# A change to a kernel

A Trainium2 kernel in raw Bass. Each change is traced through the code before it is run; then its result is given, and at the end why.

## The inputs

From the reference program:

~~~python
kernel_name = 'mk_adaln_ffn_d4_seqx_r4_2f38bd'
~~~

The reference program's inputs, by name, type and shape:

~~~text
x: float32 [32, 64, 1024]
cond_128: float32 [32, 128]
fside_S_0: float32 [64]
L0_cond_W0: float32 [128, 128]
L0_cond_b0: float32 [128]
L0_cond_W1: float32 [128, 128]
L0_cond_b1: float32 [128]
L0_cond_W2: float32 [128, 8]
L0_cond_b2: float32 [8]
L0_cond_weight: float32 [8, 64, 64, 1]
L0_cond_bias_k: float32 [8, 64]
L0_ffn_route_w: float32 [8, 1024]
L0_ffn_A: float32 [8, 16, 1024]
L0_ffn_Bw: float32 [8, 1024, 16]
L1_cond_weight: float32 [64, 16, 9]
L1_cond_c_weight: float32 [64, 128]
L1_ffn_weight: float32 [1024, 1024]
L1_ffn_bias: float32 [1024]
L2_cond_weight: float32 [64, 16, 9]
L2_cond_c_weight: float32 [64, 128]
L2_ffn_base_w: float32 [1024, 1024]
L2_ffn_base_b: float32 [1024]
L2_ffn_A: float32 [64, 1024]
L2_ffn_B: float32 [16, 1024, 64]
L2_ffn_router_w: float32 [16, 1024]
L3_cond_W0: float32 [128, 128]
L3_cond_b0: float32 [128]
L3_cond_W1: float32 [128, 128]
L3_cond_b1: float32 [128]
L3_cond_W2: float32 [128, 8]
L3_cond_b2: float32 [8]
L3_cond_weight: float32 [8, 64, 64, 1]
L3_cond_bias_k: float32 [8, 64]
L3_ffn_gate_w: float32 [1024, 8]
L3_ffn_up_w: float32 [1024, 2048]
L3_ffn_down_w: float32 [2048, 1024]
L3_ffn_fc1_w: float32 [1024, 512]
L3_ffn_fc2_w: float32 [512, 1024]
L3_ffn_expert_w: float32 [512, 512]
L3_ffn_ln_gamma: float32 [1024]
L3_ffn_ln_beta: float32 [1024]
~~~

## The kernel

This version passes the check below. Parts that the changes do not touch are left out, as marked.

~~~python
from contextlib import ExitStack
import concourse.bass as bass
from concourse import mybir
F32 = mybir.dt.float32
F32R = mybir.dt.float32r
ALU = mybir.AluOpType
ACT = mybir.ActivationFunctionType
AX = mybir.AxisListType
P = 128
BATCH, CH, D = 32, 64, 1024
NT = BATCH * CH // P
KC = D // P
HALF = D // 2
# ... lines 14 to 17 left out
GI = CH // GROUPS
# ... lines 19 to 38 left out
LAST = 224096
def slot(n):
    return 165824 + 4 * D * n
# ... lines 42 to 45 left out
def place(nc, origin, name, at, shape, dt=F32):
# ... lines 47 to 50 left out
class Scope:
# ... lines 52 to 55 left out
    def split(self, name, shape):
        return self.sb(name + "_hi", shape, F32R), self.sb(name + "_lo", shape, F32R)
# ... lines 58 to 62 left out
    def sems(self, names):
        return [self.semaphore(n) for n in names.split()]
    def slot_sems(self, name, slots=2):
        return [self.semaphore(f"{name}{i}") for i in range(slots)]
# ... lines 67 to 101 left out
    at = split_small(dve, order, at + 3, both, n, high, low)
# ... lines 103 to 131 left out
    def at(name, address, shape, dt=F32):
        return place(nc, UPPER, name, address, shape, dt)
# ... lines 134 to 152 left out
def phase_first(nc, K, A, SC):
    with ExitStack() as ctx:
        s_ = Scope(nc, ctx)
        buf = first_buffers(nc)
        pack, rows, agg, bk, h0, h1, lg, ex, att, m2, z, rz, attT, ctx12, bias3, scb, den, quo, scb127, tmp, xT, hp, h, wh, whT, small = [
# ... lines 158 to 172 left out
        po = s_.banks("po", 2)
# ... lines 174 to 181 left out
        stored_ctx, stored_bias, stored_agg, kept, mats_loaded = K["setup_stored"]
# ... lines 183 to 459 left out
        def _(dve):
# ... lines 461 to 520 left out
            for s in range(NT + LAG0):
# ... lines 522 to 555 left out
                if 0 <= s - 1 < NT:
                    slot = x[:, s - 1, :]
# ... lines 558 to 563 left out
def conv_windows(pe, out, taps, x, xs, b):
    rows = out.rearrange("k (p c) -> k p c", p=KC)
    for g in range(GROUPS):
        cols = rows[:, :, g * GI:(g + 1) * GI]
# ... lines 568 to 570 left out
def load_windows(sp, dram, t, dst, sem, parts=range(KC)):
# ... lines 572 to 574 left out
def shift_windows(act, xs, x, sem):
    act.copy(xs[0:CH, :, 0:P - 1], x[0:CH, :, 1:P]).then_inc(sem, 1)
    act.copy(xs[CH:P, :, 1:P], x[CH:P, :, 0:P - 1]).then_inc(sem, 1)
# ... lines 578 to 611 left out
    names["g_out"] = s_.sb("latent_out", [P, 2, NLAT * P])
# ... lines 613 to 622 left out
    names["cols"] = [s_.sb(n, [P, KC]) for n in ("col_max", "col_keep", "col_shift")]
# ... lines 624 to 629 left out
def phase_l1(nc, K, A, SC, s_, buf, ahead):
# ... lines 631 to 637 left out
    x1_loaded, x2_stored, y2_stored = [s_.slot_sems(n) for n in ("l1_x1_loaded", "x2_stored", "y2_stored")]
    X_loaded = s_.slot_sems("X2_loaded", 3)
    (bias_loaded, base_loaded, kept, mag_made, peaked, turned, quoted, spread, scaled, rounded, z_hi, z_lo, f_mm, xb, x2_part, x2_made,
     Xs_made, conv_done, y2_made, base_rounded, base_rest, g_mm, g_out) = s_.sems(
# ... lines 642 to 679 left out
    def sync(sp):
        sp.dma_start(bias[:], A["L1_ffn_bias"].partition_broadcast(P)).then_inc(bias_loaded, 16)
        sp.wait_ge(g_mm, 4)
# ... lines 683 to 710 left out
    def gpsimd(pool):
# ... lines 712 to 714 left out
        for s in range(NT):
# ... lines 716 to 720 left out
            if 0 <= k < KC:
                pool.wait_ge(base_rounded, k + 1)
                pool.wait_ge(z_lo, KC + k + 1)
                pool.tensor_tensor(base_lo[:, k, :], stage[:], base_hi[:, k, :].bitcast(F32), ALU.subtract).then_inc(base_rest, 1)
    def scalar(act):
        def high(t):
# ... lines 727 to 729 left out
            act.copy(z[t][0][:], y[:, t, :, :]).then_inc(z_hi, 1)
# ... lines 731 to 738 left out
        def latent_out(n):
            act.wait_ge(g_mm, n + 1)
            if n >= 2:
                act.wait_ge(g_stored[n % 2], 16 * (n // 2))
            act.copy(gout[:, n % 2, :], pg[n % 2][:]).then_inc(g_out, 1)
            act.wait_ge(g_out, n + 1)
# ... lines 745 to 757 left out
        for s in range(NT):
# ... lines 759 to 783 left out
            if 0 <= k < KC:
                act.wait_ge(base_loaded, 16 * (k + 1))
                act.wait_ge(z_lo, k + 1)
                act.copy(base_hi[:, k, :], stage[:]).then_inc(base_rounded, 1)
# ... lines 788 to 796 left out
    def vector(dve):
# ... lines 798 to 830 left out
        def round_(t0, n):
            dve.wait_ge(scaled, t0 + n)
            for p in range(KC):
                part = y[:, t0:t0 + n, p, :]
                dve.tensor_scalar(part, part, shift[:, p:p + 1], shift[:, p:p + 1], ALU.add, ALU.subtract).then_inc(rounded, 1)
        def low(t):
# ... lines 837 to 840 left out
            dve.tensor_tensor(z[t][1][:], y[:, t, :, :], z[t][0][:].bitcast(F32), ALU.subtract).then_inc(z_lo, 1)
        def add(t, h):
            half = slice(h * HALF, (h + 1) * HALF)
            if h == 0:
                dve.wait_ge(xb, t + 1)
                if t == 1:
                    dve.wait_ge(g_mm, 6)
# ... lines 848 to 920 left out
    def tensor(pe):
# ... lines 922 to 944 left out
        def latent(a, b):
            for unit in range(a, b):
                n, l = unit // NLAT, unit % NLAT
                k = LATENT[n]
                chunk, at = [(K["fcA"], 0), (K["fcB"], 4), (K["fcC"], 6)][0 if k < 4 else 1 if k < 6 else 2]
                if unit == 0:
                    pe.wait_ge(K["fc_loaded"], 16 * 4)
                if l == 0 and n >= 2:
                    pe.wait_ge(g_out, n - 1)
                last = pe.matmul(pg[n % 2][:], chunk[:, l, (k - at) * P:(k - at + 1) * P], K["exp"][:, l, :],
                                 start=l == 0, stop=l == NLAT - 1)
                if l == NLAT - 1:
                    last.then_inc(g_mm, 1)
# ... lines 958 to 962 left out
        for s in range(NT):
# ... lines 964 to 990 left out
            if s > LAG:
                if s == LAG + 1:
                    pe.wait_ge(g_out, KC)
# ... lines 994 to 1002 left out
def l2_buffers(nc, s_):
    def at(name, address, shape, dt=F32):
        return place(nc, UPPER, name, address, shape, dt)
# ... lines 1006 to 1031 left out
    assert free <= slot(13), free
    names["compare"] = at("route_compare", slot(9) + 8 * NT * RW, [P, 48, E2])
    names["prod"] = at("route_prod", slot(9) + 8 * NT * RW + 4 * NT * E2, [P, 2, NT, E2])
# ... lines 1035 to 1039 left out
    assert free <= LAST, free
    names["expert_of"], names["ids"] = at("expert_of", 223168, [P, 48], I32), at("pair_ids", 223360, [P, 48], I32)
    names["half_tmp"] = at("l2_B_half", slot(13), [P, D], F32R)
    names["rT"] = [both(f"pair_rT{i}", (LAST, TABLES)[i], [P, HALF], 4 * HALF) for i in range(2)]
    names["eo"] = [at(f"expert_out{i}", slot(9 + i), [P, D]) for i in range(4)]
# ... lines 1045 to 1052 stand in the diff
def l3_low_buffers(nc):
    names, free = {}, LOWER
    names["dn"], names["hid"] = [[], []], []
    for v in range(2):
        for i in range(2):
            names["dn"][v].append([place(nc, LOWER, f"down{v}{i}_{part}", free + 4 * D * n, [P, D], F32R)
                                   for n, part in enumerate(("hi", "lo"))])
            free += 8 * D
    for v in range(2):
        names["hid"].append([place(nc, LOWER, f"hid{v}_{part}", free + 8 * D * n, [P, 2, NT // 2 * P], F32R)
                             for n, part in enumerate(("hi", "lo"))])
        free += 16 * D
    return names
def l3_buffers(nc, s_):
    def at(name, address, shape, dt=F32):
        return place(nc, UPPER, name, address, shape, dt)
    names = {}
    names["up"] = [[at(f"up{i}_{part}", address + 4 * D * n, [P, D], F32R) for n, part in enumerate(("hi", "lo"))]
                   for i, address in enumerate((149440, slot(2)))]
    names["raw"] = [at("raw0", 157632, [P, D]), at("raw1", slot(4), [P, D])]
    names["scratch"] = at("scratch", TABLES, [P, D])
    names["x3b"], names["act_f"] = at("l3_x3b", slot(0), [P, 2, D]), at("hidden", slot(5), [P, 2, HALF])
    names["acc"] = at("acc", slot(6), [P, NT // 2, D])
# ... lines 1076 to 1084 left out
    names["pu"] = s_.ctx.enter_context(nc.psum_tensor("pu", [P, 4 * HALF], F32))
    names["pd"] = [s_.banks(f"pd{v}_", 2) for v in range(2)]
    return names
# ... lines 1088 to 1095 stand in the diff
    base = K["l2_base"]
    mats_src = SC["mats"][1].rearrange("(t b) (i o) -> t b i o", b=2, i=CH)
    bias3_rows = SC["bias3"].rearrange("b o -> (b o)")
    ranks = tr[1]
    po = [po[0:2], po[2:4]]
    out_banks = [ea, po[1]]
    py = [ea, tr]
    R1A, R1B, R2A = 15, 23, 36
    mats_loaded, bias3_loaded, d_loaded, y3_stored, y_ready, y_loaded = [s_.slot_sems(n) for n in (
        "mats3_loaded bias3_loaded delta_loaded y3_stored y_ready l2_y_loaded").split()]
    x3_loaded, x3b_stored, eo_stored = s_.slot_sems("l2_x3_loaded", 4), s_.slot_sems("x3b_stored", 4), s_.slot_sems("expert_stored", 4)
    G_loaded, B_loaded = s_.slot_sems("pair_loaded", 3), s_.slot_sems("l2_B_loaded", 4)
    (war_loaded, tables_step, blank_stored, r_mm, routed_out, y2_hi, y2_lo, base_mm, x3p_made, bias_zeroed, bias_loaded, bias_hi, bias_lo,
# ... lines 1109 to 1117 stand in the diff
        return min(4, NEXP - 4 * g)
    def load_war(act):
        act.dma_start(war[:], A["l2_war"]).then_inc(war_loaded, 16)
    def load_first_y2(act):
        for c in range(2):
            act.dma_start(y2[:, chunk(c)], tile_of(SC["y2T"], 0)[:, chunk(c)]).then_inc(y_loaded[c], 16)
    def first_y2_high(act):
        for c in range(2):
            act.wait_ge(y_loaded[c], 16)
            act.copy(y2s[0][:, chunk(c)], y2[:, chunk(c)]).then_inc(y2_hi, 1)
    def first_y2_low(pool):
        for c in range(2):
            pool.wait_ge(y2_hi, c + 1)
            pool.tensor_tensor(y2s[1][:, chunk(c)], y2[:, chunk(c)], y2s[0][:, chunk(c)].bitcast(F32), ALU.subtract).then_inc(y2_lo, 1)
# ... lines 1132 to 1150 left out
    def router_out(act, t):
# ... lines 1152 to 1156 left out
        act.copy(lg[:, t, :], ea[t % 2][:, R2:R2 + E2]).then_inc(routed_out, 1)
        act.copy(res[:, t, :], ea[t % 2][:, 0:R2]).then_inc(routed_out, 1)
    def all_expert_rows(eng):
        for b, sem in enumerate(eo_stored):
            eng.wait_ge(sem, 16 * len(range(b, NEXP, 4)))
    def mixed_tiles(s):
        return (2 * s - 2, 2 * s - 1) if s else ()
    def sync(sp):
        def x3_in(t):
            if t >= 4:
                sp.wait_ge(x3_loaded[t % 4], 16 * (t // 4))
            sp.dma_start(x3[t][:], tile_of(SC["x2"], t)).then_inc(x3_loaded[t % 4], 16)
        def x3_again(t):
            old = X3_BEFORE[t]
            sp.wait_ge(x3b_stored[old % 4], 16 * (old // 4 + 1))
            sp.wait_ge(y_mm, 2 * (old + 1))
            x3_in(t)
        def y2_in(t, c):
            sp.wait_ge(prior["y2_stored"][t % 2], 16 * (t // 2 + 1))
            sp.wait_ge(y2_lo, 2 * (t - 1) + c + 1)
            sp.dma_start(y2[:, chunk(c)], tile_of(SC["y2T"], t)[:, chunk(c)]).then_inc(y_loaded[c], 16)
        def B_in(q):
            sp.dma_start(B_raw[:, 2 * q:2 * q + 2, :], A["l2_B"][:, 2 * q:2 * q + 2, :]).then_inc(B_loaded[q // 2], 16)
        def rows_in(g):
            if g >= 3:
                sp.wait_ge(twice, g - 2)
                sp.wait_ge(row_ids, g - 2)
            sp.dma_start(G[:, g % 3, 0:rows_of(g), :], SC["pairs"][4 * g * P:(4 * g + rows_of(g)) * P, :].rearrange(
                "(n p) c -> p n c", p=P)).then_inc(G_loaded[g % 3], 16)
        def deltas_in(t):
            if t >= 2:
                sp.wait_ge(x3_made, t - 1)
            for j in range(2):
                rows = (j * NT + t) * P
                sp.dma_start(d[t % 2][j][:], SC["eo"][rows:rows + P, :]).then_inc(d_loaded[t % 2], 16)
# ... lines 1192 to 1243 left out
        sp.wait_ge(tr_mm, NGRP)
        x3_in(7)
        sp.wait_ge(twice, NGRP)
        sp.wait_ge(row_ids, NGRP)
# ... lines 1248 to 1267 left out
    def gpsimd(pool):
# ... lines 1269 to 1283 left out
        for i in range(NEXP):
            if i % 4 == 0:
                pool.wait_ge(row_ids, i // 4 + 1)
            pool.wait_ge(eo_act, i + 1)
            pool.wait_ge(eo_dve, i + 1)
            pool.indirect_dma_start(SC["eo"], bass.IndirectOffsetOnAxis(ap=ids[:, i:i + 1], axis=0), eo[i % 4][:], None,
                                    bounds_check=PAIRS - 1, oob_is_err=False).then_inc(eo_stored[i % 4], 16)
        for s in range(9):
            for t in mixed_tiles(s):
# ... lines 1293 to 1307 stand in the diff
            act.wait_ge(base_mm, 2 * (t - 1) + c + 1)
            act.copy(y2s[0][:, chunk(c)], y2[:, chunk(c)]).then_inc(y2_hi, 1)
        def B_split(e):
# ... lines 1311 to 1316 left out
            act.copy(half_tmp[R2:P, :], B_raw[R2:P, e, :]).then_inc(B_half, 1)
            act.copy(B[0:R2, e, :], B_raw[0:R2, e, :]).then_inc(B_top, 1)
        def pair_rows_twice(g):
            n = rows_of(g)
            act.wait_ge(G_loaded[g % 3], 16 * (g // 3 + 1))
            if g >= 2:
                act.wait_ge(tr_mm, g - 1)
            act.copy(Gd[:, g % 2, 0:n, :, :], G[:, g % 3, 0:n, 0:R2].unsqueeze(2).to_broadcast([P, n, 2, R2])).then_inc(twice, 1)
        def r_high(g):
            n = rows_of(g) * P
            act.wait_ge(tr_mm, g + 1)
            if g >= 2:
                act.wait_ge(eo_mm, 8 * (g - 1))
            act.copy(rT[g % 2][0][:, 0:n], tr[g % 2][:, 0:n]).then_inc(r_hi, 1)
        def expert_out(i):
            act.wait_ge(eo_mm, 2 * i + 1)
            if i >= 4:
                act.wait_ge(eo_stored[i % 4], 16 * (i // 4))
            act.copy(eo[i % 4][:, 0:HALF], out_banks[i % 2][0][:]).then_inc(eo_act, 1)
        def mats_in(t):
            if t >= 2:
                act.wait_ge(y_mm, 2 * (t - 1))
                act.wait_ge(y3_made, 2 * (t - 1))
            for b in range(2):
                part = slice(b * CH, (b + 1) * CH)
                act.dma_start(mats[part, t % 2, part], mats_src[t, b, :, :]).then_inc(mats_loaded[t % 2], 16)
            act.dma_start(bias3[:, t % 2, :], bias3_rows[t * P:(t + 1) * P].partition_broadcast(P)).then_inc(bias3_loaded[t % 2], 16)
        act.wait_ge(K["l2_loaded"], 16)
        act.copy(K["gate_s"][:, :, 0, :], K["gate"][:]).then_inc(gate_hi, 1)
        act.copy(K["ones_r"][:], K["ones"][:]).then_inc(ones_cut, 1)
# ... lines 1347 to 1350 left out
        act.copy(brow[:], brow_raw[:]).then_inc(bias_hi, 1)
# ... lines 1352 to 1380 left out
        act.wait_ge(eo_mm, 2 * NEXP)
        act.wait_ge(mats_zeroed, 1)
        mats_in(0)
        mats_in(1)
        for s in range(9):
            if 8 + s < NT:
# ... lines 1387 to 1403 stand in the diff
        first["up_hi"](act, 0)
        act.wait_ge(x3b_stored[1], 16 * 3)
        act.wait_ge(x3b_stored[2], 16 * 3)
        act.wait_ge(y_mm, 2 * 11)
        first["up_hi"](act, 1)
    def vector(dve):
        def y2_low(t, c):
            dve.wait_ge(y2_hi, 2 * t + c + 1)
            dve.tensor_tensor(y2s[1][:, chunk(c)], y2[:, chunk(c)], y2s[0][:, chunk(c)].bitcast(F32), ALU.subtract).then_inc(y2_lo, 1)
        def base_out(t):
            dve.wait_ge(x3_loaded[t % 4], 16 * (t // 4 + 1))
            dve.wait_ge(base_mm, 2 * (t + 1))
            if t == NT - 1:
                dve.wait_ge(x3_made, NT)
            for h in range(2):
                dve.tensor_tensor(x3[t][:, chunk(h)], po[t % 2][h][:], x3[t][:, chunk(h)], ALU.add).then_inc(x3p_made, 1)
        def B_low(e):
            dve.wait_ge(B_half, e + 1)
            dve.tensor_tensor(B[R2:P, e, :], B_raw[R2:P, e, :], half_tmp[R2:P, :].bitcast(F32), ALU.subtract).then_inc(B_rest, 1)
# ... lines 1423 to 1426 left out
        def choose():
# ... lines 1428 to 1432 left out
            dve.tensor_tensor(ex[:], lg[:], spread(m[:]), ALU.subtract).then_inc(route, 1)
# ... lines 1434 to 1445 left out
            dve.tensor_tensor(e2[:], m2[:], m[:], ALU.subtract).then_inc(route, 1)
# ... lines 1447 to 1455 left out
        def weigh():
# ... lines 1457 to 1469 left out
            for j in range(2):
                part = slice(j * NT, (j + 1) * NT)
                dve.tensor_tensor(val[:, part, 0:R2], res[:], w[:, part].unsqueeze(2).to_broadcast([P, NT, R2]), ALU.mult).then_inc(route, 1)
            dve.wait_ge(route, R1B)
        def rank():
# ... lines 1475 to 1479 left out
            dve.tensor_scalar(tiles[:, own], tiles[:, own], ROUND, ROUND, ALU.add, ALU.subtract).then_inc(route, 1)
# ... lines 1481 to 1489 left out
            dve.tensor_tensor(tiles[:, pad], scan2[:, own], tiles[:, own], ALU.subtract).then_inc(route, 1)
# ... lines 1491 to 1509 left out
        def row_numbers(g):
            n = rows_of(g)
            dve.wait_ge(G_loaded[g % 3], 16 * (g // 3 + 1))
            dve.tensor_copy(ids[:, 4 * g:4 * g + n], G[:, g % 3, 0:n, R2]).then_inc(row_ids, 1)
        def r_low(g):
            n = rows_of(g) * P
            dve.wait_ge(r_hi, g + 1)
            dve.tensor_tensor(rT[g % 2][1][:, 0:n], tr[g % 2][:, 0:n], rT[g % 2][0][:, 0:n].bitcast(F32), ALU.subtract).then_inc(r_lo, 1)
        def expert_out(i):
            dve.wait_ge(eo_mm, 2 * i + 2)
            if i >= 4:
                dve.wait_ge(eo_stored[i % 4], 16 * (i // 4))
            dve.tensor_copy(eo[i % 4][:, HALF:D], out_banks[i % 2][1][:]).then_inc(eo_dve, 1)
        def add_deltas(t):
            dve.wait_ge(d_loaded[t % 2], 32 * (t // 2 + 1))
# ... lines 1525 to 1528 left out
            dve.tensor_tensor(x3[t][:], x3[t][:], d[t % 2][0][:], ALU.add).then_inc(d_first, 1)
            dve.wait_ge(d_first, t + 1)
# ... lines 1531 to 1554 stand in the diff
        dve.wait_ge(gate_lo, 1)
        dve.tensor_tensor(K["gate"][0:2 * EG, 0, :], K["ident"][0:2 * EG, 0:EG], K["ident"][0:2 * EG, EG:2 * EG], ALU.add).then_inc(gate_lo, 1)
        dve.wait_ge(gate_lo, 2)
        prior["conv_out"](dve, NT - 2)
        dve.wait_ge(bias_hi, 1)
        dve.tensor_tensor(brow[BR - 1:BR, :], bias_tmp[BR - 1:BR, :], brow[BR - 1:BR, :].bitcast(F32), ALU.subtract).then_inc(bias_lo, 1)
# ... lines 1561 to 1580 left out
        dve.memset(mats[:], 0.0).then_inc(mats_zeroed, 1)
# ... lines 1582 to 1597 left out
        for s in range(9):
            for t in mixed_tiles(s):
                add_deltas(t)
            if 8 + s < NT:
                y2_low(8 + s, 0)
                y2_low(8 + s, 1)
            base_out(7 + s)
# ... lines 1605 to 1611 stand in the diff
            return split_product(pe, po[t % 2][h][:], [v[:, k * P:(k + 1) * P] for v in y2s],
                                 [v[:, k, chunk(h)] for v in base], k == 0, False)
        def base_start(t, c):
            if c == 0:
                if t >= 2:
                    pe.wait_ge(x3p_made, 2 * (t - 1))
                elif t == 1:
# ... lines 1619 to 1622 left out
                if t == 7:
                    pe.wait_ge(eo_act, NEXP - 1)
                    pe.wait_ge(eo_dve, NEXP - 1)
# ... lines 1626 to 1650 left out
        def turn_rows(g):
            pe.wait_ge(twice, g + 1)
            if g >= 2:
                pe.wait_ge(r_lo, g - 1)
# ... lines 1655 to 1658 left out
            last.then_inc(tr_mm, 1)
        def expert_tile(i):
            g, n = i // 4, i % 4
            if n == 0:
                pe.wait_ge(r_lo, g + 1)
            if i >= 2:
                pe.wait_ge(eo_act, i - 1)
                pe.wait_ge(eo_dve, i - 1)
            at = pe.value_load(expert_of[0:1, i:i + 1], min_val=0, max_val=(E2 - 1) * D)
            for h in range(2):
# ... lines 1669 to 1671 left out
                last.then_inc(eo_mm, 1)
        def mix(t):
            pe.wait_ge(x3_made, t + 1)
            pe.wait_ge(x3p_made, 2 * (t + 1))
            pe.wait_ge(mats_loaded[t % 2], 32 * (t // 2 + 1))
            if t >= 2:
                pe.wait_ge(y3_made, 2 * (t - 1))
            else:
                pe.wait_ge(eo_act, NEXP)
                pe.wait_ge(eo_dve, NEXP)
            for h in range(2):
# ... lines 1683 to 1685 left out
                last.then_inc(y_mm, 1)
# ... lines 1687 to 1723 left out
    return dict(sync=sync, gpsimd=gpsimd, scalar=scalar, vector=vector, tensor=tensor, y_ready=y_ready, y3_stored=y3_stored,
                x3b_stored=x3b_stored, x3p_made=x3p_made, y3_made=y3_made,
                ahead=dict(war=load_war, y2_load=load_first_y2, y2_high=first_y2_high, y2_low=first_y2_low, tables=make_tables,
                           router=router, router_out=router_out, r_mm=r_mm))
def split_product(pe, out, lhs, rhs, first, last):
    pairs = [(0, 0)] + [(0, 1)] * (len(rhs) > 1) + [(1, 0)] * (len(lhs) > 1)
    for n, (a, b) in enumerate(pairs):
        mm = pe.matmul(out, lhs[a], rhs[b], start=first and n == 0, stop=last and n == len(pairs) - 1)
    return mm
def phase_l3(nc, K, A, SC, out, s_, buf, prior):
    HT = NT // 2
    TOK = HT * P
    NB = TOK // HALF
    dn, hid, scratch, logits, top, gate_sum, sums, up, raw, acc, x3b, act_f, gamma, pu_all, pd = [buf[n] for n in (
        "dn hid scratch logits top gate_sum sums up raw acc x3b act_f gamma pu pd").split()]
    nmean, ssq, root, inv = buf["rows"]
    y, y_raw, gate, eps = K["y"], K["y_raw"], K["gate_s"], buf["eps"]
    y_ready, y3_stored, x3b_stored, x3p_made, y3_made = [prior[n] for n in (
        "y_ready y3_stored x3b_stored x3p_made y3_made").split()]
    gT = scratch[0:2 * EG, :]
    pu = [pu_all[:, q * HALF:(q + 1) * HALF] for q in range(2 * NB)]
    up_loaded, y_loaded, beta_added = s_.slot_sems("up_loaded"), s_.slot_sems("y3_loaded"), s_.slot_sems("beta_added")
    x3b_loaded, out_stored = K["x3b_loaded"], K["out_stored"]
# ... lines 1747 to 1754 stand in the diff
    ORDER = [0, 2, 1, 3]
    def first_raw(sp, i):
        sp.dma_start(raw[i][:], tile_of(A["up"], i)).then_inc(up_loaded[i], 16)
    def mixed_stored(eng):
# ... lines 1759 to 1765 stand in the diff
    def first_up_lo(dve, i):
        dve.wait_ge(up_hi, i + 1)
        dve.tensor_tensor(up[i][1][:], raw[i][:], up[i][0][:].bitcast(F32), ALU.subtract).then_inc(up_lo, 1)
    def prime(pe):
# ... lines 1770 to 1772 left out
        pe.sem_inc(dn_mm, 2 * HT)
        pe.sem_inc(added, 4)
    def steps(body):
        def fori(eng):
            for half in range(2):
# ... lines 1778 to 1780 left out
                with eng.Fori(0, (HPAIR - 2) // 2) as i:
# ... lines 1782 to 1787 left out
    def sync(sp):
# ... lines 1789 to 1796 left out
                sp.wait_ge(up_lo, 2 * g + i + 1)
                sp.dma_start(raw[i][:], tile_of(downs, c + i)).then_inc(dn_loaded[u][i], 16)
        for half in range(2):
# ... lines 1800 to 1806 stand in the diff
                    pair(NPAIR * half + 2 + 2 * n + r, 2 + 2 * n + r, r, False)
            for j in range(HPAIR, NPAIR):
                pair(NPAIR * half + j, j, j % 2, True)
# ... lines 1810 to 1821 stand in the diff
            for T in range(HT * half, HT * (half + 1)):
                pool.dma_start(tile_of(SC["x3b"], T), A["L3_ffn_ln_beta"].partition_broadcast(P), accum_op=ALU.add).then_inc(beta_added[half], 16)
        def body(g, u, use, half, front, back, lat=False, lat_back=False, first=False, end=False):
            if end and front:
                load_y(g)
            if end:
                for t in range(HT):
                    T = HT * (half - 1) + t
                    pool.wait_ge(out_made, T + 1)
                    pool.dma_start(tile_of(out, T), acc[:, t, :]).then_inc(out_stored, 16)
            if front:
                for i in range(2):
                    pool.wait_ge(dn_hi, 2 * g + i + 1)
                    pool.tensor_tensor(dn[u][i][1][:], raw[i][:], dn[u][i][0][:].bitcast(F32), ALU.subtract).then_inc(dn_lo, 1)
# ... lines 1836 to 1839 left out
    def scalar(act):
        def up_part(g, i):
            act.wait_ge(up_loaded[i], 16 * (g + 1))
            act.wait_ge(up_mm, Q * g + (ORDER.index(NB * i + NB - 1 if i else 1) + 1 if isinstance(g, int) and g == 1 else NB * (i + 1)))
            act.copy(up[i][0][:], raw[i][:]).then_inc(up_hi, 1)
        def dn_part(u, use, i):
            act.wait_ge(dn_loaded[u][i], 16 * use)
            act.copy(dn[u][i][0][:], raw[i][:]).then_inc(dn_hi, 1)
        def load(T):
# ... lines 1849 to 1856 stand in the diff
                act.activation(pu_all[:, 0:D], acc[:, T % HT, :], ACT.Square, bias=nmean[:, T:T + 1],
                               accum_out=ssq[:, T:T + 1]).then_inc(ssq_made, 1)
                act.wait_ge(ssq_made, T + 1)
                act.activation(root[:, T:T + 1], ssq[:, T:T + 1], ACT.Sqrt, bias=eps[:, 0:1], scale=1.0 / D).then_inc(rooted, 1)
                if 0 < T % HT < HT - 1:
                    act.wait_ge(out_made, T)
                    load(T + 1)
        def body(g, u, use, half, front, back, lat=False, lat_back=False, first=False, end=False):
            if end:
                if half == 1:
                    mixed_stored(act)
# ... lines 1868 to 1874 stand in the diff
            if opening:
                act.wait_ge(x3b_stored[0], 16 * 4)
                act.wait_ge(y3_made, 2 * NT)
            def turn_gate(n):
                act.wait_ge(g_mm, NB * half + n + 1)
                if end:
                    act.wait_ge(out_made, HT * half)
                act.copy(gT[:, n * HALF:(n + 1) * HALF], pd[n][0][0:2 * EG, :]).then_inc(gT_made, 1)
# ... lines 1883 to 1885 left out
            for k, q in enumerate(ORDER if opening else range(Q)):
                i, cols = q // NB, slice((q % NB) * HALF, (q % NB + 1) * HALF)
# ... lines 1888 to 1890 left out
                if k == 0:
                    act.wait_ge(dn_mm, HT * (g + 2 if end else g + 1))
                if lat:
                    act.copy(hid[u][0][:, i, cols], pu[q]).then_inc(h_hi, 1)
                else:
# ... lines 1896 to 1901 left out
                    act.copy(hid[u][0][:, i, cols], act_f[:, k % 2, :]).then_inc(h_hi, 1)
# ... lines 1903 to 1911 left out
    def vector(dve):
        def up_rest(g, i):
            dve.wait_ge(up_hi, 2 * g + i + 1)
            dve.tensor_tensor(up[i][1][:], raw[i][:], up[i][0][:].bitcast(F32), ALU.subtract).then_inc(up_lo, 1)
        first_up_lo(dve, 1)
        def add(g, t, half, lat_back, first, end):
            dve.wait_ge(dn_mm, HT * g + 2 * (t + 1) if end else HT * (g + 1) + t + 1)
            T = HT * half + t
            for h in range(2):
                part, bank = acc[:, t, h * HALF:(h + 1) * HALF], pd[t % 2][h][:]
# ... lines 1922 to 1927 left out
                else:
                    last = dve.tensor_tensor(part, bank, part, ALU.add)
                last.then_inc(added, 2 if end else 1)
        def centre(T):
# ... lines 1932 to 1936 left out
            dve.scalar_tensor_tensor(out=scratch[:], in0=acc[:, T % HT, :], scalar=nmean[:, T:T + 1], in1=gamma[:],
                                     op0=ALU.add, op1=ALU.mult).then_inc(weighed, 1)
        def finish(T):
# ... lines 1940 to 1943 left out
            dve.wait_ge(x3b_loaded[T % 2], 16 * (T // 2 + 1))
            dve.scalar_tensor_tensor(out=acc[:, T % HT, :], in0=scratch[:], scalar=inv[:, T:T + 1], in1=x3b[:, T % 2, :],
                                     op0=ALU.mult, op1=ALU.add).then_inc(out_made, 1)
# ... lines 1947 to 1953 stand in the diff
                dve.max(out=top[:, t, :], in_=logits[:, t * EG:(t + 1) * EG]).then_inc(topped, 1)
            dve.wait_ge(topped, HT * (half + 1))
# ... lines 1956 to 1963 stand in the diff
                        finish(T - 1)
                    add(g, t, half - 1, lat_back, first, end)
                    dve.wait_ge(added, 2 * HT * (g - 2) + 4 * (t + 2))
                    dve.tensor_scalar(nmean[:, T:T + 1], sums[:, T, 0:1], sums[:, T, 1:2], -1.0 / D,
                                      ALU.add, ALU.mult).then_inc(centred, 1)
# ... lines 1969 to 1974 stand in the diff
            elif first:
                mixed_stored(dve)
            opening = isinstance(g, int) and g == 0
            for k, q in enumerate(ORDER if opening else range(Q)):
                if front:
                    i, cols = q // NB, slice((q % NB) * HALF, (q % NB + 1) * HALF)
                    dve.wait_ge(h_hi, Q * g + k + 1)
                    dve.tensor_tensor(hid[u][1][:, i, cols], pu[q] if lat else act_f[:, k % 2, :],
                                      hid[u][0][:, i, cols].bitcast(F32), ALU.subtract).then_inc(h_lo, 1)
# ... lines 1984 to 1991 left out
                    add(g, 2 * q + 1, half, lat_back, first, end)
        steps(body)(dve)
# ... lines 1994 to 2000 stand in the diff
            i, n = q // NB, q % NB
            pe.wait_ge(up_lo, 2 * g + i + 1)
            y_there(pe, n, half)
            pe.wait_ge(h_lo, Q * g + (ORDER.index(q) if isinstance(g, int) and g == 1 else q) + 1)
            for k in range(KC):
                last = split_product(pe, pu[q], [w[:, k * P:(k + 1) * P] for w in up[i]],
                                     [v[:, k, n * HALF:(n + 1) * HALF] for v in y], k == 0, k == KC - 1)
            last.then_inc(up_mm, 1)
        def downward(g, u, t):
# ... lines 2010 to 2013 left out
            pe.wait_ge(added, 2 * (HT * (g - 1) + t + 1))
# ... lines 2015 to 2019 left out
        def downward_both(g, t):
# ... lines 2021 to 2023 left out
            if t < 2:
                pe.wait_ge(added, 2 * (HT * (g - 2) + t + 1))
            else:
                pe.wait_ge(added, 2 * HT * (g - 2) + 4 * t)
# ... lines 2028 to 2033 left out
        def body(g, u, use, half, front, back, lat=False, lat_back=False, first=False, end=False):
# ... lines 2035 to 2037 left out
            def gate_block(n):
                y_there(pe, n, half)
                for k in range(KC):
                    cols = slice(n * HALF, (n + 1) * HALF)
# ... lines 2042 to 2047 left out
                last.then_inc(g_mm, 1)
            def turn_gate():
                pe.wait_ge(gT_made, NB * (half + 1))
# ... lines 2051 to 2053 left out
                last.then_inc(g_turned, 1)
            if isinstance(g, int) and g == 0:
                pe.wait_ge(x3p_made, 2 * NT)
                gate_block(0)
                pe.wait_ge(y3_made, 2 * NT)
# ... lines 2059 to 2064 left out
                pe.wait_ge(g_out, half + 1)
            elif isinstance(g, int) and g % NPAIR == 0 and front:
                pe.wait_ge(added, 2 * (HT * g + 2))
                for n in range(NB):
                    gate_block(n)
                pe.wait_ge(ssq_made, HT * half)
# ... lines 2071 to 2074 left out
                pe.wait_ge(g_out, half + 1)
            elif not end:
                for q in range(Q):
                    if front:
# ... lines 2079 to 2085 left out
def build(nc, A, out):
    SC = {}
    for name, shape in (("bias3", (BATCH, CH)), ("g", (NLAT, P, KC, P)), ("x1", (NT, P, D)), ("x2", (NT, P, D)),
                        ("y2T", (NT, P, D)), ("x3b", (NT, P, D))):
# ... lines 2090 to 2096 stand in the diff
    with ExitStack() as ctx:
        s = Scope(nc, ctx)
        K = dict(ident=s.sb("ident", [P, P]))
# ... lines 2100 to 2106 left out
        K["l2_base"] = s.split("l2_base", [P, KC, D])
        K["taps_loaded"], K["l0_loaded"], K["l2_loaded"] = s.sems("taps_loaded l0_weights_loaded l2_weights_loaded")
        K["x3b_loaded"] = s.slot_sems("x3b_loaded")
        K["g_stored"] = s.slot_sems("g_stored")
        K["out_stored"], K["fc_loaded"] = s.sems("out_stored fc_loaded")
        K["setup_stored"] = s.sems("ctx_stored bias3_stored agg_stored setup_kept mats0_loaded")
# ... lines 2113 to 2236 left out
~~~

## The check

Each version is built for the chip and then run in the instruction-level simulator with its race detector on. The run must end, and the outputs must be finite and agree with the reference within bounds. A version can fail by a data race, a semaphore race, a deadlock, NaN or inf, wrong values, a read of memory that it has not written, or a refusal by the build. The simulator fills memory that was never written with NaN and refuses most reads of bytes that still belong to an earlier tile.

## Change 1, to the kernel above

~~~diff
--- before.py
+++ after.py
@@ -1045,8 +1045,7 @@
     names["x3"] = [at(f"l2_x3_{t}", slot(n), [P, D]) for t, n in enumerate(X3_AT)]
     names["d"] = [[at(f"delta{u}{j}", slot(9 + 2 * u + j), [P, D]) for j in range(2)] for u in range(2)]
     names["mats"], names["bias3"] = at("mats3", 228288, [P, 2, P]), at("l2_bias3", TABLES, [P, 2, P])
-    names["y3"] = [at("l2_y3_0", slot(7), [P, D]), at("l2_y3_1", LAST, [P, D])]
-    names["y3h"] = [at("l2_y3h_0", slot(1), [P, D], F32R), at("l2_y3h_1", slot(13), [P, D], F32R)]
+    names["y3"] = [at(f"l2_y3_{i}", address, [P, D]) for i, address in enumerate((slot(7), LAST, slot(1), slot(13)))]
     names["y"], names["y_raw"] = both("y3", UPPER, [P, KC, D], 4 * KC * D), at("y3_raw", UPPER + 4 * KC * D, [P, KC, D])
     names["ea"], names["tr"], names["po"] = s_.banks("l2_ea", 2), s_.banks("l2_tr", 2), s_.banks("l2_po", 4)
     return names
@@ -1088,8 +1087,8 @@
 def phase_l2(nc, K, A, SC, s_, buf, first, prior):
     B, B_raw, y2s, y2, war, blank, lg, below, every, pos, expert_of, ids, G, Gd, res, brow, brow_raw, bias_tmp, val, taken, pick = [buf[n] for n in (
         "B B_raw y2s y2 war blank lg below every pos expert_of ids G Gd res brow brow_raw bias_tmp val taken pick").split()]
-    half_tmp, rT, eo, x3, d, mats, bias3, y3, y3h, y, y_raw, ea, tr, po = [buf[n] for n in (
-        "half_tmp rT eo x3 d mats bias3 y3 y3h y y_raw ea tr po").split()]
+    half_tmp, rT, eo, x3, d, mats, bias3, y3, y, y_raw, ea, tr, po = [buf[n] for n in (
+        "half_tmp rT eo x3 d mats bias3 y3 y y_raw ea tr po").split()]
     ge, key, lg2, ex, posf, steps, count, steps_int, pair_int, compare, prod = [buf[n] for n in (
         "ge key lg2 ex posf steps count steps_int pair_int compare prod").split()]
     m, kmax, m2, e2, z, tot, w, tiles, scan1, scan2 = [buf[n] for n in "m kmax m2 e2 z tot w tiles scan1 scan2".split()]
@@ -1109,9 +1108,9 @@
      ones_cut, gate_hi, gate_lo, ids_made, route, exps, rank_mm, val_stored, B_top, B_half, B_rest) = s_.sems(
         "l2_war_loaded route_tables blank_stored router_mm router_out y2_hi y2_lo base_mm x3_base l2_bias_zeroed l2_bias_loaded l2_bias_hi "
         "l2_bias_lo ones_cut gate_hi gate_lo pair_ids route_step exp_done rank_mm pairs_stored l2_B_top l2_B_half l2_B_rest")
-    (row_ids, twice, tr_mm, r_hi, r_lo, eo_mm, eo_act, eo_dve, mats_zeroed, d_first, x3_made, y_mm, y3_made, y3_hi, y3_lo) = s_.sems(
+    (row_ids, twice, tr_mm, r_hi, r_lo, eo_mm, eo_act, eo_dve, mats_zeroed, d_first, x3_made, y_mm, y3_made, y3_hi) = s_.sems(
         "row_ids pair_twice pair_turned rT_hi rT_lo expert_mm expert_out_act expert_out_dve mats3_zeroed delta_first x3_made y3_mm y3_made "
-        "y3_hi y3_lo")
+        "y3_hi")
     def chunk(c):
         return slice(c * HALF, (c + 1) * HALF)
     def rows_of(g):
@@ -1293,15 +1292,12 @@
                 pool.wait_ge(x3_made, t + 1)
                 pool.wait_ge(x3p_made, 2 * (t + 1))
                 pool.dma_start(tile_of(SC["x3b"], t), x3[t][:]).then_inc(x3b_stored[t % 4], 16)
-            for t in mixed_tiles(s):
+            for t in range(NT - 4, NT) if s == 8 else () if s == 7 else mixed_tiles(s):
                 if t >= NT // 2:
                     n = t - NT // 2
-                    pool.wait_ge(y3_hi, t + 1)
-                    pool.dma_start(SC["y3"][0][:, :, n * P:(n + 1) * P],
-                                   y3h[t % 2][:].bitcast(F32).rearrange("p (k j) -> p k j", k=KC)).then_inc(y3_stored[t % 2], 16)
-                    pool.wait_ge(y3_lo, n + 1)
-                    pool.dma_start(SC["y3"][1][:, :, n * P:(n + 1) * P],
-                                   y3[t % 2][:].rearrange("p (k j) -> p k j", k=KC)).then_inc(y3_stored[t % 2], 16)
+                    pool.wait_ge(y3_made, 2 * (t + 1))
+                    pool.dma_start(SC["y3"][:, :, n * P:(n + 1) * P],
+                                   y3[n % 4][:].rearrange("p (k j) -> p k j", k=KC)).then_inc(y3_stored[t % 2], 16)
     def scalar(act):
         def y2_high(t, c):
             act.wait_ge(y_loaded[c], 16 * (t + 1))
@@ -1387,17 +1383,10 @@
                 y2_high(8 + s, 0)
                 y2_high(8 + s, 1)
             for t in mixed_tiles(s):
-                act.wait_ge(y3_made, 2 * (t + 1))
                 if t < NT // 2:
-                    if t == NT // 2 - 1:
-                        act.wait_ge(x3b_stored[1], 16 * 2)
-                        act.wait_ge(x3b_stored[2], 16 * 2)
+                    act.wait_ge(y3_made, 2 * (t + 1))
                     cols = slice(t * P, (t + 1) * P)
                     act.copy(y[0][:, :, cols], y_raw[:, :, cols]).then_inc(y3_hi, 1)
-                else:
-                    if t >= NT // 2 + 2:
-                        act.wait_ge(y3_stored[t % 2], 32 * ((t - NT // 2) // 2))
-                    act.copy(y3h[t % 2][:], y3[t % 2][:]).then_inc(y3_hi, 1)
                 if t + 2 < NT:
                     mats_in(t + 2)
         act.wait_ge(base_mm, 2 * NT)
@@ -1531,24 +1520,23 @@
             dve.tensor_tensor(x3[t][:], x3[t][:], d[t % 2][1][:], ALU.add).then_inc(x3_made, 1)
         def y3_out(t):
             dve.wait_ge(bias3_loaded[t % 2], 16 * (t // 2 + 1))
-            if t >= NT // 2 + 2:
-                dve.wait_ge(y3_stored[t % 2], 32 * ((t - NT // 2) // 2))
-            elif t == NT // 2:
-                dve.wait_ge(x3b_stored[3], 16 * 2)
+            n = t - NT // 2
+            if n >= 4:
+                dve.wait_ge(y3_stored[t % 2], 16 * (n // 2 - 1))
+            elif n in (0, 2, 3):
+                old = {0: 7, 2: 5, 3: 6}[n]
+                dve.wait_ge(x3b_stored[old % 4], 16 * (old // 4 + 1))
             for h in range(2):
                 dve.wait_ge(y_mm, 2 * t + h + 1)
                 if t < NT // 2:
                     out = y_raw[:, 4 * h:4 * h + 4, t * P:(t + 1) * P]
                 else:
-                    out = y3[t % 2][:, chunk(h)].rearrange("p (c k) -> p c k", c=4)
+                    out = y3[n % 4][:, chunk(h)].rearrange("p (c k) -> p c k", c=4)
                 dve.tensor_tensor(out, py[t % 2][h][:].rearrange("p (c k) -> p c k", c=4),
                                   bias3[:, t % 2, :].unsqueeze(1).to_broadcast([P, 4, P]), ALU.add).then_inc(y3_made, 1)
         def y3_low(t):
             cols = slice(t * P, (t + 1) * P)
             dve.wait_ge(y3_hi, t + 1)
-            if t >= NT // 2:
-                dve.tensor_tensor(y3[t % 2][:], y3[t % 2][:], y3h[t % 2][:].bitcast(F32), ALU.subtract).then_inc(y3_lo, 1)
-                return
             dve.tensor_tensor(y[1][:, :, cols], y_raw[:, :, cols], y[0][:, :, cols].bitcast(F32), ALU.subtract).then_inc(y_ready[t // 4], 1)
         dve.wait_ge(gate_hi, 1)
         dve.tensor_tensor(K["gate_s"][:, :, 1, :], K["gate"][:], K["gate_s"][:, :, 0, :].bitcast(F32), ALU.subtract).then_inc(gate_lo, 1)
@@ -1605,7 +1593,8 @@
             for t in mixed_tiles(s):
                 y3_out(t)
             for t in mixed_tiles(s):
-                y3_low(t)
+                if t < NT // 2:
+                    y3_low(t)
         first["up_lo"](dve, 0)
     def tensor(pe):
         def base_part(t, k, h):
@@ -1747,8 +1736,12 @@
     dn_loaded = [s_.slot_sems(f"down_loaded{v}") for v in range(2)]
     up_hi, up_lo, dn_hi, dn_lo, up_mm, relu, squared, h_hi, h_lo, dn_mm, added = s_.sems(
         "up_hi up_lo down_hi down_lo up_mm relu squared hid_hi hid_lo down_mm added")
-    g_mm, gT_made, g_turned, g_out, topped, g_summed = s_.sems(
-        "gate_mm gateT_made gate_turned gate_out gate_topped gate_summed")
+    g_mm, gT_made, g_turned, g_out, topped, g_summed, y_hi = s_.sems(
+        "gate_mm gateT_made gate_turned gate_out gate_topped gate_summed y3_again_hi")
+    y_lo = s_.slot_sems("y3_again_lo")
+    YP = KC // 2
+    def y_piece(n, c):
+        return slice(2 * c, 2 * c + 2), slice(n * HALF, (n + 1) * HALF)
     gamma_loaded, eps_set, centred, ssq_made, rooted, inverted, weighed, out_made = s_.sems(
         "gamma_loaded eps_set neg_mean_made sum_sq_made root_made rstd_made weighed out_made")
     Q = 2 * NB
@@ -1759,7 +1752,7 @@
         for sem in x3b_stored:
             eng.wait_ge(sem, 16 * NT // 4)
         for sem in y3_stored:
-            eng.wait_ge(sem, 32 * NT // 4)
+            eng.wait_ge(sem, 16 * NT // 4)
     def first_up_hi(act, i):
         act.wait_ge(up_loaded[i], 16)
         act.copy(up[i][0][:], raw[i][:]).then_inc(up_hi, 1)
@@ -1800,7 +1793,7 @@
             for r in range(2):
                 pair(NPAIR * half + r, r, r, False, asked=half == 0 and r == 0)
             if half == 0:
-                sp.wait_ge(y3_stored[1], 32 * NT // 4)
+                sp.wait_ge(y3_stored[1], 16 * NT // 4)
                 sp.dma_start(gamma[:], A["L3_ffn_ln_gamma"].partition_broadcast(P)).then_inc(gamma_loaded, 16)
             with sp.Fori(0, HPAIR // 2 - 1) as n:
                 for r in range(2):
@@ -1810,12 +1803,11 @@
     def gpsimd(pool):
         def load_y(g):
             for sem in y3_stored:
-                pool.wait_ge(sem, 32 * NT // 4)
+                pool.wait_ge(sem, 16 * NT // 4)
             for n in range(NB):
                 pool.wait_ge(up_mm, Q * (g + 1) - NB + 1 + n)
-                for part in range(2):
-                    cols = slice(n * HALF, (n + 1) * HALF)
-                    pool.dma_start(y[part][:, :, cols], SC["y3"][part][:, :, cols]).then_inc(y_loaded[n], 16)
+                cols = slice(n * HALF, (n + 1) * HALF)
+                pool.dma_start(y_raw[:, :, cols], SC["y3"][:, :, cols]).then_inc(y_loaded[n], 16)
         def add_beta(half):
             for sem in x3b_stored:
                 pool.wait_ge(sem, 16 * NT // 4)
@@ -1849,8 +1841,15 @@
             if T % HT == 0:
                 act.wait_ge(beta_added[T // HT], 16 * HT)
             act.dma_start(x3b[:, T % 2, :], tile_of(SC["x3b"], T)).then_inc(x3b_loaded[T % 2], 16)
-        def norm(half):
+        def y_high(n, c):
+            k, cols = y_piece(n, c)
+            act.wait_ge(y_loaded[n], 16)
+            act.copy(y[0][:, k, cols], y_raw[:, k, cols]).then_inc(y_hi, 1)
+        def norm(half, again):
             for T in range(HT * half, HT * (half + 1)):
+                if again and T % HT in (1, 2):
+                    for c in range(2):
+                        y_high(1, 2 * (T % HT - 1) + c)
                 act.wait_ge(centred, T + 1)
                 if T:
                     act.wait_ge(ssq_made, T)
@@ -1868,7 +1867,10 @@
                 load(HT * (half - 1))
                 load(HT * (half - 1) + 1)
                 act.wait_ge(h_lo, Q * g + 2)
-                norm(half - 1)
+                if front:
+                    for c in range(YP):
+                        y_high(0, c)
+                norm(half - 1, front)
             if not front:
                 return
             opening = isinstance(g, int) and g == 0
@@ -1947,7 +1949,7 @@
         def gate_top(half):
             dve.wait_ge(g_turned, half + 1)
             if half == 0:
-                dve.wait_ge(y3_stored[1], 32 * NT // 4)
+                dve.wait_ge(y3_stored[1], 16 * NT // 4)
             dve.tensor_copy(logits[:], pd[0][1][:, 0:HT * EG]).then_inc(g_out, 1)
             dve.wait_ge(g_out, half + 1)
             for t in range(HT):
@@ -1956,8 +1958,15 @@
             dve.tensor_tensor(gate_sum[:, HT * half:HT * (half + 1)].unsqueeze(2), top[:, :, 0:1], top[:, :, 1:2],
                               ALU.add).then_inc(g_summed, 1)
             dve.wait_ge(g_summed, half + 1)
+        def y_low(n, c):
+            k, cols = y_piece(n, c)
+            dve.wait_ge(y_hi, YP * n + c + 1)
+            dve.tensor_tensor(y[1][:, k, cols], y_raw[:, k, cols], y[0][:, k, cols].bitcast(F32), ALU.subtract).then_inc(y_lo[n], 1)
         def body(g, u, use, half, front, back, lat=False, lat_back=False, first=False, end=False):
             if end:
+                if front:
+                    for c in range(YP):
+                        y_low(0, c)
                 for t in range(HT):
                     T = HT * (half - 1) + t
                     if t == HT - 1:
@@ -1969,6 +1978,8 @@
                     if 0 < t < HT - 1:
                         finish(T - 1)
                     centre(T)
+                    if front and 2 <= t < 2 + YP:
+                        y_low(1, t - 2)
                 finish(T)
             if first and half:
                 dve.wait_ge(out_stored, 16 * HT)
@@ -1994,7 +2005,7 @@
     def tensor(pe):
         def y_there(pe, n, half):
             if half:
-                pe.wait_ge(y_loaded[n], 32)
+                pe.wait_ge(y_lo[n], YP)
             else:
                 pe.wait_ge(y_ready[n], 4)
         def upward(g, q, half):
@@ -2090,7 +2101,7 @@
         SC[name] = nc.dram_tensor("scratch_" + name, shape, F32).ap()
     SC["ctx"] = [nc.dram_tensor(f"scratch_ctx{i}", (BATCH, CH), F32).ap() for i in range(2)]
     SC["mats"] = [nc.dram_tensor(f"scratch_mats{i}", (BATCH, CH * CH), F32).ap() for i in range(2)]
-    SC["y3"] = [nc.dram_tensor(f"scratch_y3_{part}", (P, KC, NT // 2 * P), F32).ap() for part in ("hi", "lo")]
+    SC["y3"] = nc.dram_tensor("scratch_y3", (P, KC, NT // 2 * P), F32).ap()
     SC["pairs"] = nc.dram_tensor("scratch_pairs", ((NEXP + 1) * P, RW), F32).ap()
     SC["eo"] = nc.dram_tensor("scratch_expert_out", (PAIRS, D), F32).ap()
     SC["g2"] = SC["g"].rearrange("c p k j -> c p (k j)")
~~~

### Trace

1. The diff, hunk by hunk.
- `l2_buffers`: `y3` becomes four 4 KiB tiles at `slot(7)`, `LAST`, `slot(1)`, `slot(13)`; `y3h` goes.
- L2 names and semaphores: `y3h` and `y3_lo` go.
- Pool: one store per tile, on `y3_stored[t % 2]`. Step 7 stores none, step 8 stores 12 to 15.
- ACT: the high copies for t >= 8 go, with waits on `x3b_stored[1]`, `x3b_stored[2]` and `y3_stored`.
- DVE `y3_out`: buffer `n % 4`, with new waits. `y3_low` runs for t < 8 only.
- L3: `y_hi`, `y_lo`, `YP = 4`, `y_piece`; store totals 16*NT/4; `load_y` fills `y_raw`; ACT `y_high` and DVE `y_low` split it; PE waits on `y_lo[n]`.
- `SC["y3"]` becomes one fp32 DRAM tensor.

2. Shapes and space. NT = 16, KC = 8, D = 1024. `LAST` = 224096 plus 4096 is 228192, below `mats` at 228288. The other addresses held the old `y3[0]` and `y3h`. The store views [P, D] as [P, 8, 128] and the DRAM slice is [P, 8, 128]. The new ACT copy goes fp32 to F32R in SBUF, and the DVE subtract reads fp32 operands in SBUF, as the first-half split did. Nothing here gives the build a reason to refuse.

3. Is all stored data counted? Tiles 8, 10, 12, 14 give `y3_stored[0]` 64, and 9, 11, 13, 15 give `y3_stored[1]` 64. The new totals are 16*16/4 = 64, so these final waits take every increment.

4. Can L2 deadlock? Pool stores 8, 9 at s = 5 and 10, 11 at s = 6. `y3_out(12)` at s = 7 needs `y3_stored[0]` 16, `y3_out(13)` needs `y3_stored[1]` 16, and `y3_out(14)` and `y3_out(15)` need 32. All those stores precede the deferred ones. At s = 8 Pool needs `x3_made` 16 and `x3p_made` 32, and DVE reaches both through `add_deltas` and `base_out(15)` before `y3_out(14)`. No cycle shows.

5. ACT's removed `y3_made` wait at t >= 8: does `mats_in(t + 2)` still guard its buffers? It waits `y_mm` and `y3_made` at `2 * (t + 1)`, the same number. L3's opening still has `act.wait_ge(y3_made, 2 * NT)` before its gated work. The slot 2 write keeps its waits on `x3b_stored[1]`, `x3b_stored[2]` and `y_mm`.

6. L3 reload. `load_y` waits `up_mm` at Q*(g+1)-1+n with Q = 4, NB = 2: 4g+3 for n = 0 and 4g+4 for n = 1, the last product reading each column half. ACT's `y_high(n, c)` follows `y_loaded[n]` 16, so writing `y[0]` comes after PE's reads; DVE's write of `y[1]` follows `y_hi`. By name `y_raw` was last read by `y3_low(7)`, before DVE made tile 15, which Pool's store wait covers; its bytes are those of `y[1]`, and PE's last reads of them are covered by the `up_mm` waits of `load_y`.

7. Piece counts. n = 0 takes `y_hi` 1 to 4. At T % 8 = 1, ACT makes pieces 0 and 1 of n = 1 (`y_hi` 5, 6), and at 2 pieces 2 and 3 (7, 8). DVE consumes them after `centre` at t = 2 to 5, waiting 5 to 8. `y_lo[n]` ends at 4 = `YP`. ACT's `y_high(1, ...)` waits only for the load, which Pool issues before its `out_made` waits. The handshake closes.

8. Do the waits in `y3_out` name one store? Take t = 10, n = 2, s = 6: old = 5, so DVE waits `x3b_stored[1] >= 32`. That semaphore takes tiles 1, 5, 9, 13. Store 9 needs `x3_made` 10, which DVE gives in `add_deltas(9)` at s = 5, and `x3p_made` 20, from an earlier step. So store 9 can be in flight at the wait.

9. Was that closed before? The removed lines had ACT wait `x3b_stored[1] >= 32` and `x3b_stored[2] >= 32` at t = 7, before its `y3_hi` increment. DVE's `y3_low(7)` waited `y3_hi` 8 and only then entered s = 5, which makes tile 9. Stores 5 and 6 therefore finished before 9 and 10 were issued. That chain is gone: in the new code ACT's copy for t = 7 has no store wait.

10. The same for t = 11, n = 3: `x3b_stored[2] >= 32` means tiles 2 and 6, but tile 10 was finished by `add_deltas(10)` earlier in s = 6, so its store may add to the count. For t = 8 the wait on `x3b_stored[3] >= 32` stands at s = 5, while tile 11 is made by the same DVE at s = 6. That one closes.

11. `y3_stored` has the same shape. Old `y3_out(10)` waited 32 on `y3_stored[0]`, all increments of tile 8, before tile 10 existed. New `y3_out(12)` waits 16, while Pool at s = 6 may have issued tile 10 once `y3_made` was 22. Nothing printed makes Pool await store 8 before store 10. The 16 can come from both stores, and buffer 0 is then rewritten while store 8 may still read it. `y3_out(13)` has 9 against 11. `y3_out(14)` waits 32 while store 12 may be issued: deferral to s = 8 gates it on `base_out(15)`, which precedes `y3_out(14)` on DVE, so it does not order it after the wait.

12. Does one Pool queue close this? The Trainium skill's "DMA: Bandwidth & Descriptors" says the 16 engines finish independently, and that two in-flight DMAs sharing a semaphore can let a wait pass early because the later one's early completions fill the count. So issue order gives no line that closes it. One counterweight: the unchanged closing ACT wait `x3b_stored[1] >= 48` may also meet tile 13's store in flight, and the sync lines that might order it are left out. Whether the detector accepts same-queue increments cannot be settled from print.

13. Slot contents: `X3_AT` is left out, so whether tile 5 lies in slot 1 and tile 6 in slot 13 is not checked; the old waits show the pair {5, 6} for the pair of slots.

14. Weighing. Values, counts, operands and the L3 split hold. The weak point is four y3 buffers on two semaphores, plus store waits moved after the next store on the same semaphore. The first met is `x3b_stored[1] >= 32` in `y3_out(10)`, then `y3_stored[0] >= 16` in `y3_out(12)`. The forecast is a semaphore race, with the same-queue reservation of step 12.

Verdict before the run: it fails with a semaphore race (chance of passing: 36 in 100).

### Result

The version failed with a semaphore race.

~~~text
SemaphoreRace: DVE (I-6124) waits for semaphore $185 y3_stored0 >= 16, which can be met by Pool (I-3303) (incremented it to 16) and also by Pool (I-3313) (incremented it to 32): on hardware the wait may pass after either.
~~~

## Trying a fix

Step 11 names it: I-6124 is the `y3_stored[0] >= 16` wait of `y3_out(12)`; I-3303 is store 8 and I-3313 store 10. As a cure here, Pool awaits the earlier stores on a semaphore before the next. The same cure on `x3b_stored` covers steps 8, 10 and 12.

~~~diff
--- before.py
+++ after.py
@@ -1292,4 +1292,6 @@
                 pool.wait_ge(x3_made, t + 1)
                 pool.wait_ge(x3p_made, 2 * (t + 1))
+                if t >= 4:
+                    pool.wait_ge(x3b_stored[t % 4], 16 * (t // 4))
                 pool.dma_start(tile_of(SC["x3b"], t), x3[t][:]).then_inc(x3b_stored[t % 4], 16)
             for t in range(NT - 4, NT) if s == 8 else () if s == 7 else mixed_tiles(s):
@@ -1297,4 +1299,6 @@
                     n = t - NT // 2
                     pool.wait_ge(y3_made, 2 * (t + 1))
+                    if n >= 2:
+                        pool.wait_ge(y3_stored[t % 2], 16 * (n // 2))
                     pool.dma_start(SC["y3"][:, :, n * P:(n + 1) * P],
                                    y3[n % 4][:].rearrange("p (k j) -> p k j", k=KC)).then_inc(y3_stored[t % 2], 16)
~~~

Each store on these semaphores is now issued after all earlier ones on it have landed, so an increment that a wait did not count comes after those it counted. Pool waits only for DMAs it has already issued: 16, 32, 48 on both families, so no cycle arises. Totals stay 64. The remaining risk is a fault hidden behind this one, in the reload and split of L3 or in slot contents set by left-out lines. Chance of passing: 77 in 100.

The patched version passed the check.

The run confirms that the patched version passes the check (it was not run on a chip). The guard before the `y3` store cures the reported fault. The one before the `x3b` store was not tested alone and may add order that is already there. For n = 6 and 7 the `y3` guard is more than the reuse waits need. Pool gives up overlap between stores on one semaphore.

## Why change 1 failed

The deciding rule: an increment that a wait did not count is safe if it is ordered after that wait, or after the increments it counted. The Trainium skill's DMA page shows why an increment ordered after neither is a hazard: the 16 engines finish independently, and a later DMA's increments can fill the count of an earlier one. Before the change, the wait for all of tile 8's increments stood ahead of the making of tile 10. A chip could overwrite buffer 0 while store 8 still reads it (not run).

The trace in hindsight. The forecast was right, and step 11 decided it. The result also settles the reservation of step 12: the checker does not accept two stores' increments as ordered because both come from the Pool queue.

Step 14 is false in "The first met is `x3b_stored[1] >= 32` in `y3_out(10)`": the message names `y3_stored0`, although DVE reaches the x3b wait earlier. Step 9 is right that the printed chain is gone. Steps 8 and 10 find no printed order between stores 5 and 9, or 6 and 10. No run shows a race there, and the patched version does not settle it, since it adds that order itself.

Step 11 also named `y3_out(14)` waiting 32 while store 12 may be in flight. The patched version closes that too: Pool waits `y3_stored[0]` 32 before it issues store 12, so store 12's increments come after those of stores 8 and 10.

To carry over. When a change adds buffers to a ring stored by DMA, or moves its reuse waits, give each buffer its own completion semaphore, or see that every later store on a shared one is issued either after the reuse wait or after the stores that the wait counts have landed. One of the two is enough.
